# A change to a kernel

A Trainium2 kernel in Tile for eight cores. Each change is traced through the code before it is run; then its result is given, and at the end why.

## The reference

~~~python
import numpy as np
import jax
import jax.numpy as jnp
def _softmax(x, axis=-1):
    return jax.nn.softmax(x, axis=axis)
def _gelu(x):
    return jax.nn.gelu(x, approximate=True)
def _silu(x):
    return jax.nn.silu(x)
def _sigmoid(x):
    return jax.nn.sigmoid(x)
def _layernorm(x, axis=-1, eps=1e-5):
    m = jnp.mean(x, axis=axis, keepdims=True)
    v = jnp.var(x, axis=axis, keepdims=True)
    return (x - m) / jnp.sqrt(v + eps)
def _scatter_add(tgt, idx, src, axis=0):
    return tgt.at[idx].add(src)
def _segment_sum(src, seg, n):
    return jax.ops.segment_sum(src, seg, n)
kernel_name = 'mk_conv_preact_d1_conv_nhwc64_9be2af'
def setup_float32(seed: int = 0):
    np.random.seed(seed)
    _w = jnp.asarray
    def _rec_inputs():
        import jax
        import jax.numpy as jnp
        _gk = jax.random.key(0)
        x = -0.0001246 + 0.9999 * jax.random.normal(jax.random.fold_in(_gk, 1), (8192, 9, 9, 64), jnp.float32)
        return x
    x = _rec_inputs()
    def _L0_conv_setup():
        import jax, jax.numpy as jnp
        import numpy as np
        WS, STRIDE, GRID, HW = (3, 2, 4, 9)
        HEADS, HEAD_DIM, DIM = (4, 16, 64)
        INNER = HEADS * HEAD_DIM
        BATCH = 8192
        _RI = (np.arange(GRID) * STRIDE)[:, None] + np.arange(WS)[None, :]
        _coords = np.array([[x, y] for x in range(WS) for y in range(WS)])
        _REL = _coords[None, :, :] - _coords[:, None, :] + (WS - 1)
        key = jax.random.key(0)
        ks = jax.random.split(key, 6)
        return {'x': jax.random.normal(ks[0], (BATCH, HW, HW, DIM), jnp.float32), 'w_qkv': jax.random.normal(ks[1], (3 * INNER, DIM), jnp.float32) * 0.05, 'pos_embedding': jax.random.normal(ks[2], (2 * WS - 1, 2 * WS - 1), jnp.float32), 'w1': jax.random.normal(ks[3], (DIM // 2, INNER), jnp.float32) * 0.05, 'b1': jnp.zeros((DIM // 2,), jnp.float32), 'ln_g': jnp.ones((DIM // 2,), jnp.float32), 'ln_b': jnp.zeros((DIM // 2,), jnp.float32), 'w2': jax.random.normal(ks[4], (DIM, DIM // 2), jnp.float32) * 0.05, 'b2': jnp.zeros((DIM,), jnp.float32)}
    _L0_conv_all = _L0_conv_setup()
    _L0_conv_in = {k: v for k, v in _L0_conv_all.items() if k in ('w_qkv', 'pos_embedding', 'w1', 'b1', 'ln_g', 'ln_b', 'w2', 'b2', )}
    del _L0_conv_all
    return {
        "x": x,
        "L0_conv_w_qkv": _L0_conv_in["w_qkv"],
        "L0_conv_pos_embedding": _L0_conv_in["pos_embedding"],
        "L0_conv_w1": _L0_conv_in["w1"],
        "L0_conv_b1": _L0_conv_in["b1"],
        "L0_conv_ln_g": _L0_conv_in["ln_g"],
        "L0_conv_ln_b": _L0_conv_in["ln_b"],
        "L0_conv_w2": _L0_conv_in["w2"],
        "L0_conv_b2": _L0_conv_in["b2"],
    }
def reference_float32(x, L0_conv_w_qkv, L0_conv_pos_embedding, L0_conv_w1, L0_conv_b1, L0_conv_ln_g, L0_conv_ln_b, L0_conv_w2, L0_conv_b2):
    import jax
    import jax.numpy as jnp
    def _L0_conv_ref(x, w_qkv, pos_embedding, w1, b1, ln_g, ln_b, w2, b2):
        import jax, jax.numpy as jnp
        import numpy as np
        WS, STRIDE, GRID, HW = (3, 2, 4, 9)
        HEADS, HEAD_DIM, DIM = (4, 16, 64)
        INNER = HEADS * HEAD_DIM
        BATCH = 8192
        _RI = (np.arange(GRID) * STRIDE)[:, None] + np.arange(WS)[None, :]
        _coords = np.array([[x, y] for x in range(WS) for y in range(WS)])
        _REL = _coords[None, :, :] - _coords[:, None, :] + (WS - 1)
        b = x.shape[0]
        ri = jnp.asarray(_RI)
        rel0 = jnp.asarray(_REL[..., 0])
        rel1 = jnp.asarray(_REL[..., 1])
        qkv = jnp.einsum('bhwc,oc->bhwo', x, w_qkv)
        win = qkv[:, ri[:, None, :, None], ri[None, :, None, :], :]
        win = win.reshape(b, GRID * GRID, WS * WS, 3 * INNER)
        q, k, v = jnp.split(win, 3, axis=-1)
        def to_heads(t):
            return t.reshape(b, GRID * GRID, WS * WS, HEADS, HEAD_DIM).transpose(0, 3, 1, 2, 4)
        q, k, v = (to_heads(q), to_heads(k), to_heads(v))
        bias = pos_embedding[rel0, rel1]
        attn = jnp.einsum('bhwid,bhwjd->bhwij', q, k) * HEAD_DIM ** (-0.5) + bias
        attn = jax.nn.softmax(attn, axis=-1)
        out = jnp.einsum('bhwij,bhwjd->bhwid', attn, v)
        outf = out.transpose(0, 3, 1, 4, 2).reshape(b, WS * WS * INNER, GRID * GRID)
        tmp = outf.reshape(b, INNER, WS, WS, GRID, GRID).transpose(0, 4, 5, 2, 3, 1)
        canvas = jnp.zeros((b, HW, HW, INNER), out.dtype)
        canvas = canvas.at[:, ri[:, None, :, None], ri[None, :, None, :], :].add(tmp)
        h1 = jnp.einsum('bhwc,oc->bhwo', canvas, w1) + b1
        mu = jnp.mean(h1, -1, keepdims=True)
        var = jnp.var(h1, -1, keepdims=True)
        h1 = (h1 - mu) * jax.lax.rsqrt(var + 1e-05) * ln_g + ln_b
        h1 = jax.nn.gelu(h1, approximate=False)
        return jnp.einsum('bhwc,oc->bhwo', h1, w2) + b2
    def _gn(v, G=32, eps=1e-5):
        B_, H_, W_, C_ = v.shape
        g = v.reshape(B_, H_, W_, G, C_ // G)
        m = jnp.mean(g, axis=(1, 2, 4), keepdims=True)
        s = jnp.var(g, axis=(1, 2, 4), keepdims=True)
        return ((g - m) / jnp.sqrt(s + eps)).reshape(v.shape)
    def _ln_c(v, eps=1e-6):
        m = jnp.mean(v, axis=-1, keepdims=True)
        s = jnp.var(v, axis=-1, keepdims=True)
        return (v - m) / jnp.sqrt(s + eps)
    def _ln_t(v, eps=1e-5):
        m = jnp.mean(v, axis=-1, keepdims=True)
        s = jnp.var(v, axis=-1, keepdims=True)
        return (v - m) / jnp.sqrt(s + eps)
    def _to_tokens(v):
        B_, H_, W_, C_ = v.shape
        return v.reshape(B_, H_ * W_, C_)
    def _from_tokens(t, like):
        return t.reshape(like.shape)
    x = x + _L0_conv_ref(_gn(x), L0_conv_w_qkv, L0_conv_pos_embedding, L0_conv_w1, L0_conv_b1, L0_conv_ln_g, L0_conv_ln_b, L0_conv_w2, L0_conv_b2)
    return x
_drawn_inputs = setup_float32
def setup_float32(seed=0):
    import zlib
    import numpy as np
    out = dict(_drawn_inputs(seed))
    spreads = {'L0_conv_b1': (0.0, 0.1),
     'L0_conv_ln_g': (1.0, 0.2),
     'L0_conv_ln_b': (0.0, 0.442),
     'L0_conv_b2': (0.0, 0.1)}
    factors = {}
    for name, (base, spread) in spreads.items():
        noise = np.random.default_rng([zlib.crc32(name.encode()), seed]).standard_normal(out[name].shape)
        drawn = base * np.exp(spread * noise) if base else spread * noise
        out[name] = jnp.asarray(drawn.astype(out[name].dtype))
    for name, factor in factors.items():
        out[name] = (out[name] * factor).astype(out[name].dtype)
    return out
def setup_inputs():
    return {k: jnp.asarray(v).astype(jnp.bfloat16) for k, v in setup_float32(0).items()}
def reference(**inputs):
    out = reference_float32(**{k: v.astype(jnp.float32) for k, v in inputs.items()})
    return jax.tree.map(lambda v: v.astype(jnp.bfloat16), out)
~~~

## The kernel

This version passes the check below.

~~~python
import numpy as np
import concourse.bass as bass
from concourse import mybir
from concourse.libnrt import PhysicalAddress
from concourse.replica_groups import get_dma_mask_from_physical, logical_to_physical_core_id
BF = mybir.dt.bfloat16
F32 = mybir.dt.float32
ACT = mybir.ActivationFunctionType
ALU = mybir.AluOpType
AX = mybir.AxisListType
NCORE = 8
T = 128
NT = 8
BLK = 32
SAFE_LO = 2.0 ** -40
SAFE_HI = 2.0 ** 60
BIAS_MAX = 40.0
def input_shard_spec():
    return {}
def _consts():
    c = {}
    c["ident"] = np.eye(128, dtype=np.float32)
    p = np.arange(128)
    sec, ch = p // 64, p % 64
    same = (ch[:, None] // 2 == ch[None, :] // 2).astype(np.float32)
    c["gsum0"] = same * (sec[:, None] == 0)
    c["gsum1"] = same
    blk = (p[:, None] // 32 == p[None, :] // 32).astype(np.float32)
    c["mean32"] = blk / 32.0
    c["cent32"] = np.eye(128, dtype=np.float32) - blk / 32.0
    z = np.zeros((108, 16, 64), np.float32)
    for m in range(16):
        for h in range(4):
            z[27 * h:27 * h + 27, m, 16 * h + m] = 1.0
    c["zden"] = z.reshape(108, 1024)
    oh = np.zeros((25, 36, 27), np.float32)
    mk = np.zeros((27, 36), np.float32)
    for gx in range(4):
        for r in range(3):
            for s in range(3):
                col = gx * 9 + r * 3 + s
                for rj in range(3):
                    for sj in range(3):
                        j = rj * 9 + 2 * gx + sj
                        oh[(rj - r + 2) * 5 + (sj - s + 2), col, j] = 1.0
                        mk[j, col] = 1.0
    c["oneh"] = oh.reshape(25, 972)
    c["wmask"] = mk
    return c
class K:
    pass
def _setup(tc, nc, ins, k, pool, spool, pp, dpool):
    cn = _consts()
    scr = k.px.tile([128, 5184], BF, name="scr", tag="x")
    used = [0]
    def scratch(p, n):
        used[0] += n
        return scr[0:p, used[0] - n:used[0]]
    def const(name, temp=False):
        a = cn[name]
        d = nc.inline_tensor(a, name="cst_" + name)
        t = scratch(*a.shape) if temp else pool.tile(list(a.shape), BF, name="c_" + name)[:]
        nc.gpsimd.dma_start(out=t, in_=d[:, :])
        return t
    k.ident = const("ident")
    k.gsum0 = const("gsum0")
    k.gsum1 = const("gsum1")
    k.mean32 = const("mean32")
    cent = const("cent32", True)
    k.zden = const("zden")
    oneh = const("oneh", True)
    wmask = const("wmask", True)
    wq, w1, w2 = ins["L0_conv_w_qkv"], ins["L0_conv_w1"], ins["L0_conv_w2"]
    wqs = pool.tile([64, 3, 64], BF, name="wqs")
    nc.sync.dma_start(out=wqs[:], in_=wq[:, :].rearrange("(t o) c -> o t c", t=3))
    k.wbd = []
    for t in range(3):
        pt = pp.tile([128, 2, 1024], BF, name="ptw", tag="h")
        nc.tensor.transpose(pt[0:64, 0, 0:64], wqs[:, t, :], k.ident[0:64, 0:64])
        nc.tensor.transpose(pt[64:128, 0, 0:64], wqs[:, t, :], k.ident[0:64, 0:64])
        wb = pool.tile([128, 128], BF, name=f"wbd{t}")
        nc.vector.memset(wb[:], 0.0)
        for z in (0, 64):
            dst, src = wb[z:z + 64, z:z + 64], pt[z:z + 64, 0, 0:64]
            if t < 2:
                dst, src = dst.rearrange("p (d h) -> p h d", h=4), src.rearrange("p (h d) -> p h d", h=4)
            nc.vector.tensor_copy(out=dst, in_=src)
        k.wbd.append(wb)
    w1s = pool.tile([32, 64], BF, name="w1s")
    nc.sync.dma_start(out=w1s[:], in_=w1[:, :])
    pw = pp.tile([128, 2, 512], F32, name="pw1", tag="h")
    nc.tensor.matmul(pw[0:64, 0, 0:32], lhsT=w1s[:], rhs=cent[0:32, 0:32], start=True, stop=True)
    w1r = scratch(64, 288).rearrange("p (r o) -> p r o", o=32)
    nc.vector.tensor_copy(out=w1r, in_=pw[0:64, 0:1, 0:32].to_broadcast([64, 9, 32]))
    dr = dpool.tile([576, 32], BF, name="w1rep")
    nc.sync.dma_start(out=dr[:, :].rearrange("(c r) o -> c r o", r=9), in_=w1r)
    gt = scratch(128, 288).rearrange("p (r o) -> p r o", o=32)
    for hf in range(2):
        nc.sync.dma_start(out=gt[64 * hf:64 * hf + 64], in_=dr[:, :].rearrange("(i p) o -> p i o", p=64))
    k.wrot = pool.tile([128, 17, 32], BF, name="wrot")
    nc.vector.memset(k.wrot[:], 0.0)
    for r in range(9):
        nc.sync.dma_start(out=k.wrot[r:128:9, r:r + 9], in_=gt[r:128:9])
    k.zero = pool.tile([128, 128], BF, name="zero")
    nc.vector.memset(k.zero[:], 0.0)
    k.o2 = pool.tile([128, 17, 256], BF, name="o2")
    nc.vector.memset(k.o2[:].rearrange("p a b -> p (a b)").bitcast(mybir.dt.uint32), 0)
    w2s = pool.tile([64, 32], BF, name="w2s")
    nc.sync.dma_start(out=w2s[:], in_=w2[:, :])
    k.w2bd = pool.tile([128, 256], BF, name="w2bd")
    nc.vector.memset(k.w2bd[:], 0.0)
    pt2 = pp.tile([128, 2, 1024], BF, name="ptw2", tag="h")
    for cl in range(4):
        nc.tensor.transpose(pt2[32 * cl:32 * cl + 32, 0, 0:64], w2s[:], k.ident[0:64, 0:64])
    for cl in range(4):
        nc.vector.tensor_copy(out=k.w2bd[32 * cl:32 * cl + 32, 64 * cl:64 * cl + 64], in_=pt2[32 * cl:32 * cl + 32, 0, 0:64])
    vb = pool.tile([128, 3], BF, name="vb")
    for j, nm in enumerate(("L0_conv_b1", "L0_conv_ln_g", "L0_conv_ln_b")):
        for cl in range(4):
            nc.scalar.dma_start(out=vb[32 * cl:32 * cl + 32, j:j + 1], in_=ins[nm][:].unsqueeze(1))
    pb = pp.tile([128, 2, 512], F32, name="pb", tag="h")
    nc.tensor.matmul(pb[:, 0, 0:1], lhsT=cent, rhs=vb[:, 0:1], start=True, stop=True)
    k.vec = pool.tile([128, 4], F32, name="vec")
    nc.vector.tensor_copy(out=k.vec[:, 0:1], in_=pb[:, 0, 0:1])
    nc.vector.tensor_copy(out=k.vec[:, 1:3], in_=vb[:, 1:3])
    nc.vector.memset(k.vec[:, 3:4], 1e-5)
    k.b1c, k.lng, k.lnb, k.eps = (k.vec[:, j:j + 1] for j in range(4))
    k.b2 = pool.tile([128, 64], BF, name="b2")
    nc.sync.dma_start(out=k.b2[:], in_=ins["L0_conv_b2"][:].unsqueeze(0).to_broadcast([128, 64]))
    pos = pool.tile([25, 1], BF, name="pos")
    nc.sync.dma_start(out=pos[:], in_=ins["L0_conv_pos_embedding"][:, :].rearrange("a b -> (a b)").unsqueeze(1))
    pe = pp.tile([128, 2, 512], F32, name="pe", tag="h")
    for col in range(36):
        nc.tensor.matmul(pe[0:27, 0, col:col + 1], lhsT=oneh[:, 27 * col:27 * col + 27],
                         rhs=pos[:], start=True, stop=True)
    k.biasv = pool.tile([27, 36], F32, name="biasv")
    nc.vector.tensor_copy(out=k.biasv[:], in_=pe[0:27, 0, 0:36])
    ef = pool.tile([27, 36], F32, name="ef")
    nc.scalar.activation(out=ef[:], in_=k.biasv[:], func=ACT.Exp)
    k.expb = pool.tile([108, 36], BF, name="expb")
    eb = pool.tile([27, 36], BF, name="eb")
    nc.vector.tensor_tensor(out=eb[:], in0=ef[:], in1=wmask, op=ALU.mult)
    for h in range(4):
        nc.sync.dma_start(out=k.expb[27 * h:27 * h + 27], in_=eb[:])
    k.safe = pool.tile([128, 144], F32, name="safe")
    nc.gpsimd.memset(k.safe[:], 1.0)
    k.kbd = []
    k.vbd = []
    k.xt = []
    for j in range(2):
        kb = pool.tile([128, 216 * 32 + 640], BF, name=f"kbd{j}")
        nc.gpsimd.memset(kb[:].bitcast(mybir.dt.uint32), 0)
        k.kbd.append(kb)
        vb_ = pool.tile([108, 2, 2, 4, 2, 64, 4], BF, name=f"vbd{j}")
        nc.vector.memset(vb_[:].rearrange("p a b c d e f -> p (a b c d e f)").bitcast(mybir.dt.uint32), 0)
        k.vbd.append(vb_)
        x_ = pool.tile([128, 64, T], BF, name=f"xt{j}")
        nc.gpsimd.memset(x_[:, 45:64].rearrange("p a b -> p (a b)").bitcast(mybir.dt.uint32), 0)
        k.xt.append(x_)
    nc.scalar.preload_act_table_set("natural_log_exp_and_others")
    k.blkno = 0
class _Tile:
    def __init__(self, tc, nc, k, t, xsrc):
        self.tc, self.nc, self.k, self.t, self.xsrc = tc, nc, k, t, xsrc
        self.xt = k.xt[t % 2]
    def load(self):
        self.x = self.k.px.tile([T, 5184], BF, name="x", tag="x")
        self.nc.sync.dma_start(out=self.x[:], in_=self.xsrc)
    def transpose(self, u):
        nc, k = self.nc, self.k
        c0 = 8 * u
        n = min(8, 45 - c0)
        xv = self.x[:].rearrange("p (a c) -> p a c", c=64)
        pt = k.pg.tile([128, 1024], BF, name="pt", tag="g")
        for j in range(n):
            for s in range(2):
                nc.tensor.transpose(pt[64 * s:64 * s + 64, j * 128:j * 128 + 128], xv[:, c0 + j + 36 * s, :], k.ident)
        nc.vector.tensor_copy(out=self.xt[:, c0:c0 + n, :], in_=pt[:, 0:n * 128].rearrange("p (a b) -> p a b", b=128))
    def _stat(self, ps, q, src):
        self.nc.tensor.matmul(ps[:, 0:T], lhsT=(self.k.gsum0 if q < 9 else self.k.gsum1), rhs=src, start=(q == 0), stop=(q == 44))
    def mean(self, u):
        nc, k = self.nc, self.k
        if u == 0:
            self.ps = k.pg.tile([128, 512], F32, name="pstat", tag="g")
        for q in range(8 * u, min(45, 8 * u + 8)):
            self._stat(self.ps, q, self.xt[:, q, :])
        if u == 5:
            self.m = k.psm.tile([128, T], BF, name="m")
            nc.scalar.activation(out=self.m[:], in_=self.ps[:, 0:T], func=ACT.Copy, scale=1.0 / 162.0)
    def centre(self, u):
        nc, k = self.nc, self.k
        c0 = 9 * u
        xs = self.xt[:, c0:c0 + 9]
        nc.vector.tensor_tensor(out=xs, in0=xs, in1=self.m[:, None, :].to_broadcast([128, 9, T]), op=ALU.subtract)
        if u < 4:
            dst = self.x[:, 1152 * u:1152 * u + 1152].rearrange("p (q i) -> p q i", i=T)
        else:
            self.sq = k.psq.tile([128, 9, T], BF, name="sq")
            dst = self.sq[:]
        nc.gpsimd.tensor_tensor(out=dst, in0=xs, in1=xs, op=ALU.mult)
    def var(self, u):
        nc, k = self.nc, self.k
        if u == 0:
            self.ps = k.pg.tile([128, 512], F32, name="pstat2", tag="g")
        for q in range(9 * u, 9 * u + 9):
            self._stat(self.ps, q, self.x[:, 128 * q:128 * q + 128] if q < 36 else self.sq[:, q - 36])
        if u == 4:
            lv = k.psm.tile([128, T], F32, name="lv")
            nc.scalar.activation(out=lv[:], in_=self.ps[:, 0:T], func=ACT.Ln, scale=1.0 / 162.0, bias=k.eps)
            self.rs = k.psm.tile([128, T], BF, name="rs")
            nc.scalar.activation(out=self.rs[:], in_=lv[:], func=ACT.Exp, scale=-0.5)
    def norm(self, u):
        xs = self.xt[:, 9 * u:9 * u + 9]
        self.nc.vector.tensor_tensor(out=xs, in0=xs, in1=self.rs[:, None, :].to_broadcast([128, 9, T]), op=ALU.mult)
    def reload(self):
        self.r = self.k.px.tile([T, 5184], BF, name="xr", tag="x")
        self.nc.sync.dma_start(out=self.r[:], in_=self.xsrc)
    def bias2(self, u):
        xv = self.r[:].rearrange("p (a c) -> p a c", c=64)[:, 27 * u:27 * u + 27]
        self.nc.gpsimd.tensor_tensor(out=xv, in0=xv, in1=self.k.b2[:, None, :].to_broadcast([128, 27, 64]), op=ALU.add)
    def gelu(self):
        nc, k = self.nc, self.k
        gf = self.g[:].rearrange("p a b -> p (a b)")
        nc.scalar.activation(out=gf, in_=gf, func=ACT.Gelu, scale=k.lng, bias=k.lnb)
        nc.scalar.preload_act_table_set("natural_log_exp_and_others")
    def out(self, u):
        nc, k = self.nc, self.k
        xv = self.r[:].rearrange("p (y x c) -> p y x c", x=9, c=64)
        pt = k.pg.tile([128, 512], F32, name="pw2", tag="g")
        if u < 10:
            ey, e0 = u // 2, 2 * (u % 2)
            for j in range(2):
                nc.tensor.matmul(pt[:, 256 * j:256 * j + 256], lhsT=self.g[:, :, 5 * ey + e0 + j], rhs=k.w2bd[:], start=True, stop=True)
            ny = 2 if ey < 4 else 1
            dst = xv[:, 2 * ey:2 * ey + ny, 2 * e0:2 * e0 + 4].rearrange("p y (a b) c -> p y a (b c)", b=2)
            src = pt[:].rearrange("p (a y f) -> p y a f", a=2, y=2)[:, 0:ny]
            nc.vector.tensor_tensor(out=dst, in0=src, in1=dst, op=ALU.add)
        else:
            w2 = k.w2bd[:].rearrange("p (y x c) -> p y x c", y=2, x=2)[:, :, 0, :]
            if u == 10:
                for ey in range(4):
                    nc.tensor.matmul(pt[:, 128 * ey:128 * ey + 128].rearrange("p (a b) -> p a b", b=64),
                                     lhsT=self.g[:, :, 5 * ey + 4], rhs=w2, start=True, stop=True)
                dst, src = xv[:, 0:8, 8, :], pt[:].rearrange("p (a b) -> p a b", b=64)
            else:
                nc.tensor.matmul(pt[:, 0:64], lhsT=self.g[:, :, 24], rhs=w2[:, 0], start=True, stop=True)
                dst, src = xv[:, 8, 8, :], pt[:, 0:64]
            nc.vector.tensor_tensor(out=dst, in0=src, in1=dst, op=ALU.add)
SG = (3, 3, 3, 3, 2, 2)
class _Block:
    def __init__(self, nc, k, tl, B):
        self.nc, self.k, self.tl, self.b = nc, k, tl, B % 4
        self.kbd, self.vbd = k.kbd[B % 2], k.vbd[B % 2]
    def qk(self, u):
        nc, k = self.nc, self.k
        c0 = 15 * (u // 2)
        if u == 0:
            self.q = k.pq.tile([128, 45, 32], BF, name="q")
            self.kk = k.pk.tile([128, 45, 32], BF, name="k")
        xb = self.tl.xt[:, c0:c0 + 15].rearrange("p q (m b n) -> p q m b n", m=2, b=4)[:, :, :, self.b]
        which = 1 - u % 2
        pt = k.pg.tile([128, 512], F32, name="pqk", tag="g")
        nc.tensor.matmul(pt[:, 0:480].rearrange("p (q m n) -> p q m n", m=2, n=16), lhsT=k.wbd[which][:], rhs=xb, start=True, stop=True)
        if which:
            nc.vector.tensor_copy(out=self.kk[:, c0:c0 + 15].rearrange("p q i -> p (q i)"), in_=pt[:, 0:480])
        else:
            nc.scalar.activation(out=self.q[:, c0:c0 + 15].rearrange("p q i -> p (q i)"), in_=pt[:, 0:480], func=ACT.Copy)
    def kdiag(self):
        kd = self.kbd[:, 0:216 * 32].rearrange("p (g h f) -> p g h f", g=2, h=4)
        kf = self.kk[:].rearrange("p q i -> p (q i)")
        for h in range(4):
            src = kf[h:128:4, 0:864]
            src = bass.AP(tensor=src.tensor, offset=src.offset, ap=[list(src.ap[0]), [576, 2], [1, 864]])
            self.nc.sync.dma_start(out=kd[h:128:4, :, h], in_=src)
    def v(self, u):
        nc, k = self.nc, self.k
        if u == 0:
            self.vs = k.pv.tile([90, 4, 2, 64, 4], BF, name="vs")
        xp = self.tl.xt[:].rearrange("p q (m i) -> p (q m) i", m=2)
        pt = k.pg.tile([128, 512], F32, name="pv", tag="g")
        pv = pt[:].rearrange("p (s c f) -> p s c f", s=2, c=4)
        for c in range(4):
            nc.tensor.matmul(pv[:, :, c], lhsT=xp[:, :, 16 * self.b + 4 * u + c], rhs=k.wbd[2][:], start=True, stop=True)
        nc.scalar.activation(out=self.vs[:, u].rearrange("p s f c -> p s c f"), in_=pv[0:90], func=ACT.Copy)
    def vdiag(self):
        for gyy in range(2):
            for h in range(4):
                for im in range(2):
                    s0 = 36 * gyy + im
                    self.nc.sync.dma_start(
                        out=self.vbd[27 * h:27 * h + 27, im, gyy].rearrange("p a s f c -> p (a s) (f c)")[:, :, 64 * h:64 * h + 64],
                        in_=self.vs[s0:s0 + 53:2].rearrange("p a s f c -> p (a s) (f c)")[:, :, 64 * h:64 * h + 64])
    def score(self, u):
        nc, k = self.nc, self.k
        if u == 0:
            self.p = k.pp_.tile([108, 16, 2, 144], BF, name="p")
        n0, nn = sum(SG[:u]), SG[u]
        qv = self.q[:].rearrange("p (y x) i -> p y x i", x=9)
        sp = k.ps.tile([128, 2, 512], F32, name="s", tag="s")
        for n in range(nn):
            for im in range(2):
                for gyy in range(2):
                    for s in range(2):
                        img = 16 * im + n0 + n
                        co = ((n * 2 + im) * 2 + gyy) * 36
                        base = qv[64 * s:64 * s + 64, 2 * gyy:2 * gyy + 3, :, img]
                        ap = [list(z) for z in base.ap]
                        rows, cols = ap[1], ap[2]
                        mvap = bass.AP(tensor=base.tensor, offset=base.offset,
                                       ap=[ap[0], [cols[0] * 2, 4], [rows[0], 3], [cols[0], 3]])
                        k0 = gyy * 108 * 32 + img
                        nc.tensor.matmul(sp[:, s, co:co + 36], lhsT=self.kbd[64 * s:64 * s + 64, k0:k0 + 127 * 32 + 1:32],
                                         rhs=mvap, start=True, stop=True)
        pv = self.p[:, n0:n0 + nn].rearrange("p n m (s f) -> p s (n m) f", s=2)
        nc.scalar.activation(out=pv, in_=sp[0:108, :, 0:nn * 144].rearrange("p s (a f) -> p s a f", f=72), func=ACT.Exp, scale=0.25)
    def weigh(self, u):
        nc, k = self.nc, self.k
        n0, nn = sum(SG[:u]), SG[u]
        fl = self.p[:, n0:n0 + nn].rearrange("p n m (u f) -> p (n m u) f", f=36)
        nc.vector.tensor_tensor(out=fl, in0=fl, in1=k.expb[:, None, :].to_broadcast([108, nn * 8, 36]), op=ALU.mult)
    def den(self):
        nc, k = self.nc, self.k
        pd = k.pg.tile([128, 512], F32, name="pden", tag="g")
        for n in range(16):
            for im in range(2):
                nc.tensor.matmul(pd[64 * im:64 * im + 64, 0:144], lhsT=k.zden[:, 64 * n:64 * n + 64], rhs=self.p[:, n, im, :],
                                 start=(n == 0), stop=(n == 15))
        lden = k.psm.tile([128, 144], F32, name="lden")
        nc.scalar.activation(out=lden[:], in_=pd[:, 0:144], func=ACT.Ln)
        rec = k.psm.tile([128, 144], BF, name="rec")
        nc.scalar.activation(out=rec[:], in_=lden[:], func=ACT.Exp, scale=-1.0)
        self.sd = k.pd.tile([8, 16 * 144], BF, name="recd")
        nc.scalar.dma_start(out=self.sd[:].rearrange("c (n f) -> (c n) f", f=144), in_=rec[:])
    def spread(self):
        k = self.k
        self.rb = k.prb.tile([128, 16, 144], BF, name="rb")
        self.nc.scalar.dma_start(out=self.rb[:].rearrange("p n f -> p (n f)"), in_=self.sd[:].unsqueeze(1).to_broadcast([8, 16, 2304]))
    def av(self, u):
        nc, k = self.nc, self.k
        if u == 0:
            self.o = k.po.tile([128, 9, 16, 16], BF, name="o")
        n0, nn = sum(SG[:u]), SG[u]
        pn = k.pg.tile([128, 512], F32, name="pn", tag="g")
        for n in range(n0, n0 + nn):
            for gy in range(4):
                for im in range(2):
                    co = (n - n0) * 144 + gy * 36
                    nc.tensor.matmul(pn[64 * im:64 * im + 64, co:co + 36],
                                     lhsT=self.vbd[:, im, gy % 2, n // 4, gy // 2, :, n % 4],
                                     rhs=self.p[:, n, im, 36 * gy:36 * gy + 36], start=True, stop=True)
        nc.vector.tensor_tensor(out=self.o[:, :, n0:n0 + nn].rearrange("p i n w -> p (n w) i"),
                                in0=pn[:, 0:144 * nn].rearrange("p (a i) -> p a i", i=9),
                                in1=self.rb[:, n0:n0 + nn].rearrange("p n (w i) -> p (n w) i", i=9), op=ALU.mult)
    def rotate(self):
        k = self.k
        for r in range(9):
            self.nc.gpsimd.dma_start(out=k.o2[r:128:9, r:r + 9], in_=self.o[r:128:9].rearrange("p i n w -> p i (n w)"))
    def fold(self):
        nc, k = self.nc, self.k
        self.hp = k.ph.tile([128, 2, 512], F32, name="hp", tag="h")
        for im in range(2):
            z = slice(64 * im, 64 * im + 64)
            nc.tensor.matmul(self.hp[:, im, 0:400], lhsT=k.zero[z], rhs=k.o2[z].rearrange("p a b -> p (a b)")[:, 0:400],
                             start=True, stop=False, skip_group_check=True)
        todo = [[[] for _ in range(4)] for _ in range(2)]
        for im in range(2):
            for j in range(17):
                r, s = divmod((j - im) % 9, 3)
                cls = 2 * (r % 2) + s % 2
                todo[im][cls].append((j, r // 2, s // 2))
        while any(todo[0]) or any(todo[1]):
            for cls in range(4):
                for im in range(2):
                    if not todo[im][cls]:
                        continue
                    j, dr, ds = todo[im][cls].pop(0)
                    hv = self.hp[32 * cls:32 * cls + 32, im, 0:400].rearrange("p (n y x) -> p n y x", y=5, x=5)
                    nc.tensor.matmul(hv[:, :, dr:dr + 4, ds:ds + 4], lhsT=k.wrot[64 * im:64 * im + 64, j],
                                     rhs=k.o2[64 * im:64 * im + 64, j].rearrange("p (n y x) -> p n y x", y=4, x=4),
                                     start=False, stop=not todo[im][cls], skip_group_check=True)
    def square(self):
        nc, k = self.nc, self.k
        self.hs = k.pln.tile([128, 2, 400], BF, name="hs")
        nc.scalar.activation(out=self.hs[:], in_=self.hp[:, :, 0:400], func=ACT.Square, bias=k.b1c)
        self.hc = k.pln.tile([128, 2, 400], BF, name="hc")
        nc.vector.tensor_scalar(out=self.hc[:], in0=self.hp[:, :, 0:400], scalar1=k.b1c, scalar2=None, op0=ALU.add)
    def norm(self):
        nc, k = self.nc, self.k
        for im in range(2):
            nc.tensor.matmul(self.hp[:, im, 0:400], lhsT=k.mean32, rhs=self.hs[:, im], start=True, stop=True)
        nc.scalar.activation(out=self.hp[:, :, 0:400], in_=self.hp[:, :, 0:400], func=ACT.Ln, bias=k.eps)
        rs = k.pln.tile([128, 2, 400], BF, name="hrs")
        nc.scalar.activation(out=rs[:], in_=self.hp[:, :, 0:400], func=ACT.Exp, scale=-0.5)
        if self.b == 0:
            self.tl.g = k.pgl.tile([128, T, 25], BF, name="g")
        gv = self.tl.g[:].rearrange("p (m b n) e -> p m b (n e)", m=2, b=4)[:, :, self.b]
        nc.gpsimd.tensor_tensor(out=gv, in0=self.hc[:], in1=rs[:], op=ALU.mult)
def _pools(tc, es, k):
    def sb(name, bufs):
        return es.enter_context(tc.sbuf_pool(name=name, bufs=bufs))
    k.pc = sb("pc", 1)
    k.px = sb("px", 2)
    k.pq = sb("pq", 2)
    k.pk = sb("pk", 1)
    k.pv = sb("pv", 1)
    k.pp_ = sb("pp", 3)
    k.prb = sb("prb", 1)
    k.po = sb("po", 2)
    k.pgl = sb("pgl", 2)
    k.pln = sb("pln", 1)
    k.psq = sb("psq", 1)
    k.psm = sb("psm", 2)
    k.ps = es.enter_context(tc.psum_pool(name="ps", bufs=1))
    k.ph = es.enter_context(tc.psum_pool(name="ph", bufs=1))
    k.pg = es.enter_context(tc.psum_pool(name="pg", bufs=4))
    k.pd = es.enter_context(tc.tile_pool(name="pd", bufs=2, space=bass.MemoryType.DRAM))
def main_loop(tc, nc, k, xsrc, send, collect, nt):
    tl = [_Tile(tc, nc, k, t, xsrc(t)) for t in range(nt)]
    nb = 4 * nt
    bl = [_Block(nc, k, tl[B // 4], B) for B in range(nb)]
    f = tl[0]
    f.load()
    for u in range(6):
        f.transpose(u)
    for u in range(6):
        f.mean(u)
    for u in range(5):
        f.centre(u)
    for u in range(5):
        f.var(u)
    for u in range(5):
        f.norm(u)
    for u in range(6):
        bl[0].qk(u)
    bl[0].kdiag()
    def at(B):
        return bl[B] if 0 <= B < nb else None
    def step(B):
        t, b = divmod(B, 4)
        cur, nxt = at(B), at(B + 1)
        front = tl[t + 1] if t + 1 < nt else None
        back = tl[t - 1] if 0 <= t - 1 < nt else None
        done = tl[t - 2] if 0 <= t - 2 < nt else None
        for s in range(6):
            fold = []
            cols = []
            full = []
            late = []
            if cur:
                cur.score(s)
                late.append(lambda: cur.weigh(s))
            if b == 3 and s == 0 and back:
                back.gelu()
            mix = at(B - 1) if s >= 3 else at(B - 2)
            if mix:
                cols.append(lambda: mix.av((s + 3) % 6))
            if s == 1 and at(B - 1):
                cols.append(at(B - 1).den)
            if s == 2 and at(B - 1):
                cols.insert(0, at(B - 1).spread)
            if s < 4 and nxt:
                full += [lambda u=u: nxt.qk(u) for u in ((0, 1), (2, 3), (4,), (5,))[s]]
                if s == 3:
                    late.append(nxt.kdiag)
            if 1 <= s < 5 and cur:
                full.append(lambda: cur.v(s - 1))
                if s == 4:
                    late.append(cur.vdiag)
            old = at(B - 3)
            if old and s == 2:
                fold += [old.fold, old.square]
            if s == 3 and at(B - 2):
                late.append(at(B - 2).rotate)
            if b == 0:
                if front:
                    if s == 0 and t == 0:
                        front.load()
                    cols.append(lambda: front.transpose(s))
                    if s:
                        full.append(lambda: front.mean(s - 1))
                if s < 2 and done:
                    full += [lambda u=u: done.out(u) for u in (8 + 2 * s, 9 + 2 * s)]
                if s == 2 and done:
                    send(t - 2, done.r)
            if b == 1:
                if front:
                    if s == 0:
                        full.append(lambda: front.mean(5))
                    else:
                        late.append(lambda: front.centre(s - 1))
                    if s >= 3:
                        full.append(lambda: front.var(s - 3))
                if back and s == 1:
                    back.reload()
            if b == 2:
                if front:
                    if s < 2:
                        full.append(lambda: front.var(s + 3))
                    elif s < 5:
                        late.append(lambda: front.norm(s - 2))
                    else:
                        late += [lambda: front.norm(3), lambda: front.norm(4)]
                if back and 2 <= s < 5:
                    late.append(lambda: back.bias2(s - 2))
            if b == 3:
                if back and s >= 2:
                    full += [lambda u=u: back.out(u) for u in (2 * s - 4, 2 * s - 3)]
                if s == 3 and t + 2 < nt:
                    tl[t + 2].load()
            if s == 3:
                j, part = (t - 2, b - 1) if b else (t - 3, 3)
                if 0 <= j < nt - 1:
                    late.append(lambda: collect(j, ((1, 2), (3, 4), (5, 6), (7,))[part]))
            if old and s == 4:
                full.append(old.norm)
            for u in fold + cols + full:
                u()
            for u in late:
                u()
    for B in range(nb + 5):
        step(B)
    collect(nt - 1, (1, 2, 3, 4, 5, 6, 7))
def _chip_root(arm):
    rank = arm.logical % NCORE
    phys = logical_to_physical_core_id(arm.logical - rank, arm.node_id_4)
    pa = PhysicalAddress.from_phys(phys, node_id=arm.node_id_4)
    return rank, pa, get_dma_mask_from_physical(arm.pa.phys, phys)
def _mask_of(arm, rank):
    src = logical_to_physical_core_id(arm.logical - arm.logical % NCORE + rank, arm.node_id_4)
    dst = logical_to_physical_core_id(arm.logical - arm.logical % NCORE, arm.node_id_4)
    return get_dma_mask_from_physical(src, dst)
def _send(tc, nc, cc, t, r, recv, outf):
    for arm in tc.SwitchCoreId([mybir.EngineType.Pool]):
        rank, pa, mask = _chip_root(arm)
        if rank:
            cc.remote_dma(recv[t][rank - 1], r[:], remote_sem=cc.sems[t], pid=pa.pnc,
                          routing_id=pa.rid, dma_engine_mask=mask)
        else:
            if t == 0:
                cc.wait_entry_barrier(synchronizes=[recv[0][:]])
            nc.gpsimd.dma_start(out=outf[t * T:t * T + T, :], in_=r[:])
def _collect(tc, nc, cc, t, recv, outf, ranks):
    for arm in tc.SwitchCoreId([mybir.EngineType.Pool]):
        if arm.logical % NCORE:
            continue
        if 1 in ranks:
            inc = sum(bin(_mask_of(arm, r)).count("1") for r in range(1, NCORE))
            cc.wait_inc(cc.sems[t], inc, acquire=[recv[t][:]])
        for r in ranks:
            nc.gpsimd.dma_start(out=outf[r * NT * T + t * T:r * NT * T + t * T + T, :], in_=recv[t][r - 1])
def kernel(tc, ins, outs):
    from contextlib import ExitStack
    nc = tc.nc
    pid = nc.sync.partition_id()
    k = K()
    with ExitStack() as es, nc.allow_low_precision(reason="bf16 storage"):
        _pools(tc, es, k)
        x2 = ins["x"][:, :, :, :].rearrange("b h w c -> b (h w c)")
        outf = outs[0][:, :, :, :].rearrange("b h w c -> b (h w c)")
        pdr = es.enter_context(tc.tile_pool(name="pdr", bufs=1, space=bass.MemoryType.DRAM))
        recv = [pdr.tile([NCORE - 1, T, 5184], BF, name=f"recv{t}") for t in range(NT)]
        cc = es.enter_context(tc.collective(replica_groups=[list(range(NCORE))], shared_outs=[r[:] for r in recv], sems=NT))
        _setup(tc, nc, ins, k, k.pc, None, k.ph, k.pd)
        def xsrc(t):
            return x2[bass.ds(pid * (NT * T) + t * T, T), :]
        def send(t, r):
            _send(tc, nc, cc, t, r, recv, outf)
        def collect(t, ranks):
            _collect(tc, nc, cc, t, recv, outf, ranks)
        with tc.manual_schedule():
            main_loop(tc, nc, k, xsrc, send, collect, NT)
def bench_kernel(tc, ins, outs):
    from contextlib import ExitStack
    nc = tc.nc
    k = K()
    with ExitStack() as es, nc.allow_low_precision(reason="bf16 storage"):
        _pools(tc, es, k)
        _setup(tc, nc, ins, k, k.pc, None, k.ph, k.pd)
        x2 = ins["x"][:, :, :, :].rearrange("b h w c -> b (h w c)")
        outf = outs[0][:, :, :, :].rearrange("b h w c -> b (h w c)")
        with tc.manual_schedule():
            main_loop(tc, nc, k, lambda t: x2[t * T:t * T + T, :], lambda t, xt: nc.sync.dma_start(out=outf[t * T:t * T + T, :], in_=xt[:]), lambda t, ranks: None, NT)
~~~

## The check

Each version is built for the chip and then run in the instruction-level simulator with its race detector on. The run must end, and the outputs must be finite and agree with the reference within bounds. A version can fail by a data race, a semaphore race, a deadlock, NaN or inf, wrong values, a read of memory that it has not written, or a refusal by the build. The simulator fills memory that was never written with NaN and refuses most reads of bytes that still belong to an earlier tile. Tile gives a tile its slot at its first write; tiles of one tag take their slots in the order in which the code first writes them, while other ready work may be reordered; a deadlock over slots is found when the kernel is built.

## Change 1, to the kernel above

~~~diff
--- before.py
+++ after.py
@@ -433,90 +433,77 @@
     for u in range(6):
         bl[0].qk(u)
     bl[0].kdiag()
+    for u in range(4):
+        bl[0].v(u)
+    bl[0].vdiag()
     def at(B):
         return bl[B] if 0 <= B < nb else None
+    def tile(t):
+        return tl[t] if 0 <= t < nt else None
     def step(B):
         t, b = divmod(B, 4)
-        cur, nxt = at(B), at(B + 1)
-        front = tl[t + 1] if t + 1 < nt else None
-        back = tl[t - 1] if 0 <= t - 1 < nt else None
-        done = tl[t - 2] if 0 <= t - 2 < nt else None
-        for s in range(6):
-            fold = []
-            cols = []
-            full = []
-            late = []
+        cur, prv, old, nxt = at(B), at(B - 1), at(B - 2), at(B + 1)
+        front, back, done = tile(t + 1), tile(t - 1), tile(t - 2)
+        for u in range(6):
             if cur:
-                cur.score(s)
-                late.append(lambda: cur.weigh(s))
-            if b == 3 and s == 0 and back:
-                back.gelu()
-            mix = at(B - 1) if s >= 3 else at(B - 2)
-            if mix:
-                cols.append(lambda: mix.av((s + 3) % 6))
-            if s == 1 and at(B - 1):
-                cols.append(at(B - 1).den)
-            if s == 2 and at(B - 1):
-                cols.insert(0, at(B - 1).spread)
-            if s < 4 and nxt:
-                full += [lambda u=u: nxt.qk(u) for u in ((0, 1), (2, 3), (4,), (5,))[s]]
-                if s == 3:
-                    late.append(nxt.kdiag)
-            if 1 <= s < 5 and cur:
-                full.append(lambda: cur.v(s - 1))
-                if s == 4:
-                    late.append(cur.vdiag)
-            old = at(B - 3)
-            if old and s == 2:
-                fold += [old.fold, old.square]
-            if s == 3 and at(B - 2):
-                late.append(at(B - 2).rotate)
-            if b == 0:
-                if front:
-                    if s == 0 and t == 0:
-                        front.load()
-                    cols.append(lambda: front.transpose(s))
-                    if s:
-                        full.append(lambda: front.mean(s - 1))
-                if s < 2 and done:
-                    full += [lambda u=u: done.out(u) for u in (8 + 2 * s, 9 + 2 * s)]
-                if s == 2 and done:
-                    send(t - 2, done.r)
-            if b == 1:
-                if front:
-                    if s == 0:
-                        full.append(lambda: front.mean(5))
-                    else:
-                        late.append(lambda: front.centre(s - 1))
-                    if s >= 3:
-                        full.append(lambda: front.var(s - 3))
-                if back and s == 1:
-                    back.reload()
-            if b == 2:
-                if front:
-                    if s < 2:
-                        full.append(lambda: front.var(s + 3))
-                    elif s < 5:
-                        late.append(lambda: front.norm(s - 2))
-                    else:
-                        late += [lambda: front.norm(3), lambda: front.norm(4)]
-                if back and 2 <= s < 5:
-                    late.append(lambda: back.bias2(s - 2))
-            if b == 3:
-                if back and s >= 2:
-                    full += [lambda u=u: back.out(u) for u in (2 * s - 4, 2 * s - 3)]
-                if s == 3 and t + 2 < nt:
-                    tl[t + 2].load()
-            if s == 3:
+                cur.score(u)
+            if prv:
+                prv.av(u)
+            if cur:
+                cur.weigh(u)
+            if u == 2:
                 j, part = (t - 2, b - 1) if b else (t - 3, 3)
                 if 0 <= j < nt - 1:
-                    late.append(lambda: collect(j, ((1, 2), (3, 4), (5, 6), (7,))[part]))
-            if old and s == 4:
-                full.append(old.norm)
-            for u in fold + cols + full:
+                    collect(j, ((1, 2), (3, 4), (5, 6), (7,))[part])
+        if b == 0 and t == 0 and front:
+            front.load()
+        if nxt:
+            for u in range(6):
+                nxt.qk(u)
+            nxt.kdiag()
+        if old:
+            old.fold()
+            old.square()
+        if prv:
+            prv.rotate()
+        if cur:
+            cur.den()
+        extra = []
+        if b == 0:
+            if front:
+                extra += [lambda u=u: front.transpose(u) for u in range(6)]
+            if done:
+                extra += [lambda u=u: done.out(u) for u in range(6, 12)]
+        if b == 1:
+            if front:
+                extra += [lambda: [front.mean(u) for u in range(6)]] + [lambda u=u: front.centre(u) for u in range(5)]
+            if back:
+                extra.append(back.reload)
+        if b == 2:
+            if front:
+                extra += [lambda: [front.var(u) for u in range(5)]] + [lambda u=u: front.norm(u) for u in range(5)]
+            if back:
+                extra += [lambda u=u: back.bias2(u) for u in range(3)]
+        if b == 3:
+            if back:
+                extra += [lambda u=u: back.out(u) for u in range(6)]
+            if t + 2 < nt:
+                tl[t + 2].load()
+        vs = [lambda u=u: nxt.v(u) for u in range(4)] if nxt else []
+        while extra or vs:
+            for u in vs[:1] + extra[:2]:
                 u()
-            for u in late:
-                u()
+            vs, extra = vs[1:], extra[2:]
+        if nxt:
+            nxt.vdiag()
+        if old:
+            old.norm()
+        if cur:
+            cur.spread()
+        if b == 2 and back:
+            back.gelu()
+        if b == 0 and done:
+            send(t - 2, done.r)
     for B in range(nb + 5):
         step(B)
     collect(nt - 1, (1, 2, 3, 4, 5, 6, 7))
~~~

### Trace

1. Hunks in order.
   - Prologue: adds `bl[0].v(u)` for u 0..3 and `bl[0].vdiag()`, touching `vs` (pool pv, 1 buffer), tag g PSUM and `vbd[0]`.
   - Helper `tile(t)`; `old` becomes `at(B - 2)` (it was `at(B - 3)`), `prv` is `at(B - 1)`.
   - Inner loop: `cur.score(u)`, `prv.av(u)`, `cur.weigh(u)`, collect at u == 2. Touches p, sp, pn, o, rb.
   - After it: front.load, nxt.qk and kdiag, old.fold and square, prv.rotate, cur.den.
   - `extra`: whole-tile work, interleaved with `nxt.v`.
   - Tail: nxt.vdiag, old.norm, cur.spread, back.gelu at b == 2, send at b == 0.
   - No tile, pool, shape or operand is altered inside the methods.

2. Prologue v. `v` reads `self.tl.xt[:]`, all 64 q columns. Columns 0..44 are written by transpose and normalised by `f.norm(u)` for u 0..4 (9 each, 45), and 45..63 by the setup memset. `vdiag` writes `vbd[0]`, which setup zeroed; the off-diagonal part stays zero. In the loop block 0 is never given v again, since only `nxt.v` remains and nxt starts at 1. Each block gets v exactly once.

3. Does `vdiag` of block B+1 overwrite a `vbd` still wanted? `self.vbd = k.vbd[B % 2]`, so block B+1 shares with B-1. At step B, `prv.av(u)` for B-1 runs for all six u before `nxt.vdiag()`. Step 1: av(0) reads vbd[0], then vdiag(2) rewrites vbd[0]. Step 2: av(1) reads vbd[1], filled at step 0. The order traced is reader before writer, and Tile tracks that WAR. `vs` has one buffer, and vdiag(B+1) reads it in the same step, before v(B+2) in the next.

4. rb, one buffer. `cur.spread()` at the end of step B writes rb(B); the last reader of rb(B-1) is `prv.av(5)` in the same step, earlier. av(B) runs at step B+1 with rb(B) present. den(B) comes after all six `cur.weigh(u)`, so it sums weighted p, and sets `self.sd` before spread uses it. The sums SG = 3,3,3,3,2,2 give 16, so all of p and o are covered.

5. p has three buffers: p(B) first written at step B, last read by av(B) at B+1; two are live. q has two: qk(B+1) follows score(B), so q(B-1) is dead. kk has one and is read by kdiag directly after. kbd: kdiag(B+1) writes kbd[(B+1)%2], last read by score(B-1) one step earlier. Score(B+1) follows at the next step.

6. o2 is one buffer with the block distance shortened. Step B: `old.fold()` reads block B-2, which was put there by `prv.rotate()` of step B-1; then `prv.rotate()` puts B-1. Step 1: old None, rotate(0). Step 2: fold(0), rotate(1). Last: step 32 (nb = 32) fold(30), rotate(31); step 33 fold(31). rotate(B-1) needs all of o(B-1), which av(0..5) finished in the loop above. o has two buffers, o(B-1) first written at step B and read by rotate in that step.

7. hp (tag h, one slot) lives from fold to norm in one step. `square` reads it twice, then norm overwrites it with start=True and reads back. Does any other tag h tile intervene? Only setup uses that tag. hs, hc and hrs have one buffer each and are consumed by `old.norm()` in the same step. No slot cycle forms here.

8. PSUM tag g, 4 banks. Formerly pstat stayed open across many g tiles; now `lambda: [front.mean(u) for u in range(6)]` opens and closes it in one call, m being written at u == 5. The same holds for var, whose u == 4 writes rs. Every g tile is therefore written and read before the next is first written by the code, so no tile waits for a slot whose release stands later. sp is read by Exp in its own score call before the next score.

9. The lambdas: single items bind `u=u`; the list comprehensions have their own u. `extra[:2]` keeps order, so mean precedes centre and var precedes norm. b == 0: transposes 0..5. b == 1: mean, then centre (m exists). b == 2: var reads x and sq left by centre, then norm. b == 3: nxt = block 0 of tile t+1 does qk and v on a fully normalised xt.

10. Does front.transpose at b == 0 strike xt still in use? xt[(t+1)%2] belonged to tile t-1, whose last qk and v now occur at step b == 2 of t-1, earlier than before. Clear.

11. Tag x, two slots, in write order: scr 0, x0 1, x1 0 (step 0), x2 1 (step 3), xr0 0 (step 5), x3 1 (step 7), xr1 0 (step 9). x1's last read is var at step 2, before xr0. x2's is var at step 6, before x3. xr0's is send at step 8, before xr1. End: x7 slot 1 (step 23), xr5 slot 0 (25), xr6 slot 1 (29, after var of tile 7 at step 26), xr7 slot 0 at step 33, after send(5) at step 28. No cycle, since each release precedes the demand.

12. g of a tile. Block 4t's norm is at step 4t+2, where `self.b == 0` creates g. Blocks 1..3 follow at 4t+3, 4t+4, 4t+5. `back.gelu()` at step 4(t+1)+2 = 4t+6 comes after all four. Is any out earlier than gelu? out(0..5) is at 4t+7 and out(6..11) at 4t+8 via done = tile(t'-2), t' = t+2. All twelve calls run once. g has two buffers: g(t) first written at 4t+2, and g(t-2) last read at 4t, in step b == 0. Reload 4t+5, bias2 at 4t+6, out after; so r is complete at send, 4t+8.

13. Gelu and tables: gelu is followed by `preload_act_table_set`, and the next Exp or Ln comes at the following step. The Trainium skill's ScalarE page (Activation LUTs) says a function missing from the active set does not fault but gives wrong results, and that a pass normally puts a load before every activation that needs one; the restoring preload still follows gelu directly, as the method writes it.

14. send and collect. send(t-2) at the end of step b == 0; collect part 0 of that tile at b == 1, u == 2, with `cc.wait_inc` once per tile. Parts 1 and 2 at b == 2, 3, part 3 at the next b == 0 with j = t-3. For j = 6: step 33, 34, 35 (t = 8), and 36 (t = 9, b = 0). j = 7: gelu at 34, out at 35 and 36, send at the end of step 36, and then the final collect. range(nb + 5) ends at 36, so nothing is lost. Core 0 waits for sends that no other core makes depend on core 0's later work: only rank 0 has the waits, apart from the entry barrier. Each semaphore has one wait, as each t has its own.

15. Engines and operands: no new operand, only reordering. gpsimd still gets SBUF operands and DMAs only. Cross-block DMA hazards (o2, vbd, kbd, recd) are on tiles whose dependences Tile tracks; the internals of `manual_schedule` are not printed. Space is unchanged.

16. Weighing. Nothing traced fails: every consumer has its producer at an earlier step, and single-buffered tiles such as rb, vs, kk, hp and hc are released before the next demand. The riskiest new access is `nxt.vdiag()` rewriting the vbd of B-1 in the step that reads it, closed by `prv.av(u)` standing wholly before it. The forecast is a pass, with a residual risk in the unseen scheduling and race tracking.

Verdict before the run: it passes the check (chance of passing: 88 in 100).

### Result

The version passed the check.

## Why change 1 passed

A near version gave wrong values:

~~~text
AssertionError: relative error 2.055510e-01 > 2e-2
assert 0.2055510326610007 < 0.02
~~~

From that version to this one:

~~~diff
--- before.py
+++ after.py
@@ -456,6 +456,4 @@
                 if 0 <= j < nt - 1:
                     collect(j, ((1, 2), (3, 4), (5, 6), (7,))[part])
-        if prv:
-            prv.rotate()
         if b == 0 and t == 0 and front:
             front.load()
@@ -467,4 +465,6 @@
             old.fold()
             old.square()
+        if prv:
+            prv.rotate()
         if cur:
             cur.den()
~~~

The place that the near version broke is `k.o2`, allocated once in `_setup` and shared by every block. `rotate` copies a block's `self.o` into it and `fold` reads it one step later.

At step B, `old` is block B-2, put into `o2` by `prv.rotate()` of step B-1, and `prv` is B-1. The code first runs `old.fold()`, then `prv.rotate()`, so the read of B-2 precedes its overwrite by B-1. Step 2 folds 0 and then rotates 1; step 33 folds 31 and rotates nothing, since `at(32)` is None.

The near version had `prv.rotate()` above `old.fold()`. Step 2 then rotates 1 first, and fold(0) reads block 1's output. Blocks 0 to 30 each fold their successor's attention; only 31 folds its own. The result stays finite and no access is unordered, so the message is plain wrong values, `relative error 2.055510e-01 > 2e-2`.

The rule comes from the code: when one buffer carries data between steps, the old reader must stand before the new writer in program order. Dependence tracking keeps the order that is written; it cannot tell which block was meant. The kernel before the change had the same order, `old.fold` at `s == 2` and `rotate` at `s == 3`.

The trace in hindsight. The forecast was right. Step 6 decided it: it gave "Step 2: fold(0), rotate(1)" and "step 33 fold(31)", which is the order that the near version reverses. Step 16 nevertheless named `nxt.vdiag()` as the riskiest access.

Step 10 is false in part: "last qk and v now occur at step b == 2 of t-1, earlier than before". Only v moved, from b == 3 to b == 2; qk of block 3 already ran as `nxt.qk` at b == 2.

Step 16 overstates when it says that "every consumer has its producer at an earlier step": `prv.rotate()` reads the `o` that `prv.av(u)` finishes in the same step, and `cur.spread()` reads the `self.sd` that `cur.den()` sets in the same step. In those cases the producer only stands earlier in the code of that step, as steps 4 and 6 had said.

Step 15 rested on the unprinted internals of `manual_schedule`. The pass settles that doubt for the build and the simulator, not for a chip, which is not run.

To carry over. When a software-pipelined loop is reordered, check for each single buffer carried between steps, such as `o2`, that the older block's reader still stands before the newer block's writer within the step.
